# A change to a kernel

A Trainium2 kernel in raw Bass. Each change is traced through the code before it is run; then its result is given, and at the end why.

## The inputs

The reference program's inputs, by name, type and shape:

~~~text
x: float32 [256, 512]
src: int32 [4352]
dst: int32 [4352]
edge_weight: float32 [4352]
L0_gnn_W: float32 [512, 512]
L0_gnn_b: float32 [512]
L0_mix_W_qkv: float32 [512, 1536]
L0_mix_random_matrix: float32 [64, 32]
L0_mix_W_out: float32 [512, 512]
L0_mix_b_out: float32 [512]
L0_ffn_Wg: float32 [512, 8]
L0_ffn_bg: float32 [8]
L0_ffn_W1: float32 [8, 512, 64]
L0_ffn_b1: float32 [8, 64]
L0_ffn_W2: float32 [8, 64, 512]
L0_ffn_b2: float32 [8, 512]
L1_gnn_weight: float32 [512, 512]
L1_gnn_bias: float32 [512]
L1_mix_w_qkv: float32 [1536, 512]
L1_mix_b_qkv: float32 [1536]
L1_mix_w_proj: float32 [512, 512]
L1_mix_b_proj: float32 [512]
L1_mix_w_feat: float32 [256, 512]
L1_ffn_ln1_g: float32 [512]
L1_ffn_ln1_b: float32 [512]
L1_ffn_Wr: float32 [512, 64]
L1_ffn_codebook: float32 [64, 64]
L1_ffn_W1: float32 [64, 512, 64]
L1_ffn_b1: float32 [64, 64]
L1_ffn_W2: float32 [64, 64, 512]
L1_ffn_b2: float32 [64, 512]
L1_ffn_Ws1: float32 [512, 1024]
L1_ffn_bs1: float32 [1024]
L1_ffn_Ws2: float32 [1024, 512]
L1_ffn_bs2: float32 [512]
L1_ffn_ffln_g: float32 [512]
L1_ffn_ffln_b: float32 [512]
L1_ffn_Wf1: float32 [512, 64]
L1_ffn_bf1: float32 [64]
L1_ffn_Wf2: float32 [64, 512]
L1_ffn_bf2: float32 [512]
~~~

## The kernel

This version passes the check below. Parts that the changes do not touch are left out, as marked.

~~~python
from contextlib import ExitStack
import numpy as np
import concourse.bass as bass
from concourse import mybir
ALU = mybir.AluOpType
ACT = mybir.ActivationFunctionType
F32 = mybir.dt.float32
F32R = mybir.dt.float32r
F16 = mybir.dt.float16
I32 = mybir.dt.int32
U32 = mybir.dt.uint32
P = 128
T = 256
D = 512
NT = T // P
KT = D // P
# ... lines 17 to 21 left out
E0 = 8
E1 = 64
DFF = 64
# ... lines 25 to 41 left out
SLOTS = 4
RAWS = 4
UNSPLIT = 2
V0, GNN0, OUT0, UP0, DOWN0, GNN1, K1, Q1, V1, PROJ1, FFN1 = range(11)
# ... lines 46 to 56 left out
BODY = 4
LAPS = (len(FFN1_ORDER) - STEADY) // BODY
assert SLOTS == BODY and RAWS == BODY
def at(n, lap, step):
    return n if lap is None else lap * step + n
def raw_index(i):
# ... lines 63 to 69 stand in the diff
SMALL = HD + KT * E0
ST_FEAT, ST_RF = 0, KT * M1
# ... lines 72 to 81 stand in the diff
    "bn": LN, "mv": LN, "var": LN, "rstd": LN, "xn": NORMS,
    "turned": NORMS, "hi": CUTS, "lo": CUTS,
# ... lines 84 to 90 stand in the diff
    stage, _, what = name.rpartition("_")
    before = 0
    for other, times in SERIES.get(what, ()):
        if other == stage:
            return f"all_{what}", before
        before += times
    return name, 0
def nth(name, n):
    return series(name)[1] + n
# ... lines 100 to 105 left out
def gnn_kernel(nc, x, edges, stream, cols, small, bg, rows0, rows1, codebook, b2_0, b2_1, wf2, out):
    with ExitStack() as ctx:
# ... lines 108 to 110 left out
        def sem(name):
            name = series(name)[0]
            if name not in sems:
                sems[name] = ctx.enter_context(nc.semaphore(name))
            return sems[name]
        bank = [ctx.enter_context(nc.psum_tensor(f"bank{i}", [P, 512], F32)) for i in range(8)]
        raw = sb("raw", [P, RAWS, 2048])
        w_hi = [sb(f"w_hi{i}", [P, 2048], F32R) for i in range(SLOTS)]
        w_lo = [sb(f"w_lo{i}", [P, 2048], F32R) for i in range(SLOTS)]
# ... lines 120 to 123 left out
        xn = sb("xn", [P, NT, D])
        xT_hi = sb("xT_hi", [P, 1024], F32R)
        xT_lo = sb("xT_lo", [P, 1024], F32R)
# ... lines 127 to 130 left out
        wide_hi = sb("wide_hi", [P, 2048], F32R)
        wide_lo = sb("wide_lo", [P, 2048], F32R)
# ... lines 133 to 137 left out
        fb = sb("fb", [P, 1024])
        adj_hi = sb("adj_hi", [P, 2, 512], F32R)
        adj_lo = sb("adj_lo", [P, 2, 512], F32R)
        sel = sb("sel", [P, (GROUPS - SHARED_GROUPS) * P], F16)
        rows = sb("rows", [P, 3, D])
        colsb = sb("colsb", [P, COLS])
        smr = sb("small_raw", [P, SMALL])
        b2s = sb("b2s", [E1 + 1, D])
        wf2s = sb("wf2s", [P, D])
        cbs = sb("cbs", [64, E1])
        bgs = sb("bgs", [P, E0])
        ident = sb("ident", [P, P])
# ... lines 150 to 155 left out
        ones = sb("ones", [P, P], F32R)
# ... lines 157 to 168 left out
        lg = sb("logits", [P, NT, E1])
# ... lines 170 to 172 left out
        topf = sb("topf", [P, NT, 8])
        wk = sb("wk", [P, NT, 8])
        comb = sb("comb", [P, NT, P])
        comb2 = xn[:, 1, 0:NT * P].rearrange("p (n e) -> p n e", n=NT)
        combT = blockmask
        combT16 = iota[:, 0:T // 2].bitcast(F16)
        rT = xn[0:64, 0, 0:T]
        iota2 = smr[:, 0:64].bitcast(F16)
# ... lines 181 to 195 left out
        def tile_of(t, tt):
            return t[:, 0:KT * T].rearrange("p (k t) -> p k t", k=KT)[:, :, tt * P:(tt + 1) * P]
        def tile_of_bank(b):
            return bank[b][:, :].rearrange("p (k t) -> p k t", k=KT)
        def values(t, tt, at=0, to=D // 2):
# ... lines 201 to 207 left out
        def _(sp):
            sp.dma_start(edge_i[:, 2, :], edges[:, 2, :]).then_inc(sem("ew_in"), 16)
            for tt in range(NT):
                sp.dma_start(xs[:, tt, :], x[tt * P:(tt + 1) * P, :]).then_inc(sem(f"x{tt}_in"), 16)
            def load(r, lap=None):
                if r >= RAWS + UNSPLIT:
                    sp.wait_ge(sem("raw_used"), at(r - RAWS - UNSPLIT + 1, lap, BODY))
                elif r >= RAWS:
                    sp.wait_ge(sem("fold_done"), nth("fold_done", 2 * (r - RAWS) + 2))
                sp.dma_start(raw[:, r % RAWS, :], stream[at(r, lap, BODY)]).then_inc(sem(f"raw_in{r % RAWS}"), 16)
            sp.dma_start(smr[:, :], small).then_inc(sem("small_in"), 16)
            load(0)
# ... lines 220 to 226 stand in the diff
            sp.dma_start(cbs[:, :], codebook).then_inc(sem("codebook_in"), 16)
            sp.dma_start(rows[:, 0:2, :], rows1[0:2, :].partition_broadcast(P)).then_inc(sem("rows1_in"), 16)
            steady = N_RAW - LAPS * BODY
            for r in range(3, steady):
                load(r)
                if r == 10:
                    sp.wait_ge(sem("o_done"), nth("o_done", 2))
                    sp.dma_start(rows[:, ROW_V1, :], rows1[ROW_V1, :].partition_broadcast(P))\
                      .then_inc(sem("v1_row_in"), 16)
                if r == 14:
                    sp.wait_ge(sem("ffn0_out"), 2)
                    sp.dma_start(b2s[0:E1, :], b2_1).then_inc(sem("b2_1_in"), 16)
                    sp.wait_ge(sem("wf2_zero"), 1)
                    sp.dma_start(wf2s[64:P, :], wf2).then_inc(sem("wf2_in"), 16)
                    sp.dma_start(wf2s[0:1, :], rows1[4:5, :]).then_inc(sem("wf2_in"), 16)
# ... lines 242 to 244 left out
            sp.wait_ge(sem("y_done"), 2)
            sp.dma_start(out[0:P, :], xs[:, 0, :]).then_inc(sem("stored"), 16)
            for h in range(2):
                a = slice(h * 256, (h + 1) * 256)
                sp.wait_ge(sem("y_done"), 3 + h)
                sp.dma_start(out[P:2 * P, a], xs[:, 1, a]).then_inc(sem("stored"), 16)
            sp.wait_ge(sem("stored"), 16 * 3)
        @block.gpsimd
        def _(pool):
            pool.memset(mhalf[:, :], -0.5).then_inc(sem("mhalf_made"), 1)
            pool.memset(ident[:, :], 0.0).then_inc(sem("zeroed"), 1)
# ... lines 256 to 272 left out
            def base1():
                pool.wait_ge(sem("rows1_in"), 16)
                for n, row in enumerate((ROW_GNN1, ROW_PROJ1)):
                    for tt in range(NT):
# ... lines 277 to 280 left out
                        pool.tensor_tensor(base[:, tt, :], (base if n else xs)[:, tt, :], rows[:, row, :],
                                           ALU.add).then_inc(sem("base1"), 1)
# ... lines 283 to 295 left out
            pool.memset(fb[0:64, 0:T], 1.0).then_inc(sem("f2_ones"), 1)
            rsqrt("ln5")
        def weights_ready(eng, i, lap=None):
            eng.wait_ge(sem("raw_used"), at(raw_index(i) - UNSPLIT + 1, lap, BODY))
        @block.tensor
        def _(pe):
# ... lines 302 to 305 left out
            def early(o, parts, late, first=True):
                for k, (a_hi, a_lo, b_hi, b_lo) in enumerate(parts):
                    pe.matmul(o, a_hi, b_hi, start=(first and k == 0), stop=False)
                    if late == "a":
                        pe.matmul(o, a_hi, b_lo, start=False, stop=False)
                    else:
                        pe.matmul(o, a_lo, b_hi, start=False, stop=False)
            def after_low(o, parts, late, event, n):
                pe.wait_ge(sem(event), nth(event, n))
                for k, (a_hi, a_lo, b_hi, b_lo) in enumerate(parts):
                    x, y = (a_lo, b_hi) if late == "a" else (a_hi, b_lo)
                    ins = pe.matmul(o, x, y, start=False, stop=(k == len(parts) - 1))
                return ins
            def grouped(o, parts, late, event, n, first=True):
                early(o, parts, late, first)
                return after_low(o, parts, late, event, n)
            def token_parts(t_hi, t_lo, i, tt):
                return [(t_hi[:, kt * T + tt * P:kt * T + (tt + 1) * P], t_lo[:, kt * T + tt * P:kt * T + (tt + 1) * P],
                         w_hi[i % SLOTS][:, kt * D:(kt + 1) * D], w_lo[i % SLOTS][:, kt * D:(kt + 1) * D])
                        for kt in range(KT)]
            def keep_clock(n, b, operand):
                for _ in range(n):
                    pe.matmul(bank[b][:, :], operand[:, 0:P], operand[:, 0:512], start=True, stop=True)
            def turn(tag, tt, halved=False):
                pe.wait_ge(sem(f"{tag}_xn"), nth(f"{tag}_xn", tt + 1))
                for kt in range(KT):
                    b = bank[(4 if halved and kt >= KT // 2 else 6) + tt]
                    ins = pe.transpose(b[:, kt * P:(kt + 1) * P], xn[:, tt, kt * P:(kt + 1) * P], ident[:, :])
                ins.then_inc(sem(f"{tag}_turned"), 1)
# ... lines 335 to 431 left out
            for tt in range(NT):
                for h in range(2):
                    a = slice(tt * P, (tt + 1) * P)
                    pe.matmul(bank[3][:, 384 + 2 * tt:386 + 2 * tt], adj_hi[:, h, a], ones[:, 0:2], start=(h == 0), stop=False)
                    ins = pe.matmul(bank[3][:, 384 + 2 * tt:386 + 2 * tt], adj_lo[:, h, a], ones[:, 0:2], start=False,
                                    stop=(h == 1))
            ins.then_inc(sem("deg_done"), 1)
            pe.wait_ge(sem("pr_b_lo"), nth("pr_b_lo", 1))
            aggregate("agg0_done", 0, 0)
# ... lines 441 to 451 stand in the diff
                    .then_inc(sem("o_done"), 1)
            def spread(tag, g, n, lap=None):
                if g:
                    pe.wait_ge(sem(f"{tag}_act_lo"), at(nth(f"{tag}_act_lo", 2 * g - 2), lap, BODY))
                units = sel[:, n * P:(n + 1) * P] if lap is None else sel[:, bass.ds(lap * (2 * P) + n * P, P)]
                pe.matmul(bank[6 + g % 2][:, 0:T], units, combT16[:, :], start=True, stop=True)\
                  .then_inc(sem(f"{tag}_spread"), 1)
            def up_part(tag, i, g, j, mm):
                for kt in range(KT):
                    a = slice(kt * D + (2 * j + mm) * P, kt * D + (2 * j + mm + 1) * P)
                    b = slice(kt * T, (kt + 1) * T)
                    ins = mm3(bank[2 + j][:, mm * T:(mm + 1) * T], w_hi[i % SLOTS][:, a],
                              w_lo[i % SLOTS][:, a], xT_hi[:, b], xT_lo[:, b], kt == 0, kt == KT - 1)
                if mm == 1:
                    ins.then_inc(sem(f"{tag}_up"), 1)
            def up_half(tag, i, g, j, lap=None):
                weights_ready(pe, i, lap)
                if g:
                    pe.wait_ge(sem(f"{tag}_act"), at(nth(f"{tag}_act", 4 * g - 2 + 2 * j), lap, 2 * BODY))
# ... lines 471 to 482 left out
            def down(tag, i, g, lap=None):
                weights_ready(pe, i, lap)
                for j in range(2):
                    pe.wait_ge(sem(f"{tag}_act_lo"), at(nth(f"{tag}_act_lo", 2 * g + j + 1), lap, BODY))
# ... lines 487 to 489 left out
                    ins.then_inc(sem(f"{tag}_down"), 1)
            def last_down(tag, i, g, b2_in, experts):
                weights_ready(pe, i)
                pe.wait_ge(sem(b2_in), 16)
                pe.wait_ge(sem("shared_in"), 16)
# ... lines 495 to 511 stand in the diff
                pe.wait_ge(sem("ln1_full"), tt + 1)
# ... lines 513 to 551 stand in the diff
            turn("ln2", 0)
            pe.wait_ge(sem("ln2_hi"), nth("ln2_hi", 1))
            early(bank[0][:, :], first, "a")
            turn("ln2", 1)
            after_low(bank[0][:, :], first, "a", "ln2_lo", 1).then_inc(sem("s_done"), 1)
            pe.wait_ge(sem("ln2_hi"), nth("ln2_hi", 2))
            pe.wait_ge(sem("x2"), 2)
            grouped(bank[1][:, :], token_parts(xT_hi, xT_lo, GNN1, 1), "a", "ln2_lo", 2).then_inc(sem("s_done"), 1)
# ... lines 560 to 687 left out
        def _(act):
# ... lines 689 to 691 left out
            def high_block(i, lap=None):
                r = raw_index(i)
                act.wait_ge(sem(f"raw_in{r % RAWS}"), at(nth(f"raw_in{r % RAWS}", 16 * (r // RAWS + 1)), lap, 16))
                if i >= SLOTS:
                    event, n = last_use(i - SLOTS)
                    act.wait_ge(sem(event), at(nth(event, n), lap, BODY))
                act.activation(w_hi[i % SLOTS][:, :], raw[:, r % RAWS, :], ACT.Copy).then_inc(sem("hi_cut"), 1)
            def high_static():
                r = RAW_STATIC
                act.wait_ge(sem("static_scaled"), 1)
                act.activation(st_hi[:, :], raw[:, r % RAWS, 0:STATIC], ACT.Copy).then_inc(sem("static_hi_cut"), 1)
            def high(tag, o, i, wait, n, scale=1.0):
                act.wait_ge(sem(wait), nth(wait, n))
                act.activation(o, i, ACT.Copy, scale=scale).then_inc(sem(f"{tag}_hi"), 1)
            def high_turned(tag, o, tt):
                high(tag, tile_of(o, tt), tile_of_bank(6 + tt), f"{tag}_turned", tt + 1)
# ... lines 708 to 722 left out
            for j in range(ET):
# ... lines 724 to 738 left out
                if j == 21:
                    high("q", qf_hi[:, :], fb[:, 0:512], "q_f", 1)
                if j == 22:
                    elu_exp("k", fb[:, 512:1024], xn[:, 0, :])
                if j == 23:
                    high("k", kf_hi[:, :], xn[:, 1, :], "k_f", 1)
                if j in (25, 29):
# ... lines 746 to 752 stand in the diff
                high("adj", adj_hi[:, h, :], bank[h][:, :], "hot_used", ET)
            high("kv", wide_hi[:, 0:2 * ZW], fb[:, 0:2 * ZW], "ksums", 2)
            high("pr_b", pr_hi[:, D:2 * D], bank[7][:, :], "g_b_done", 1)
            high_block(3)
            for tt in range(NT):
                high_turned("z", v_hi, tt)
# ... lines 759 to 761 left out
            for tt in range(NT):
                act.wait_ge(sem("ln1_turned"), nth("ln1_turned", tt + 1))
                act.activation(tile_of(fb, tt), tile_of_bank(6 + tt), ACT.Copy).then_inc(sem("ln1_full"), 1)
                high_turned("ln1", xT_hi, tt)
            for tt in range(NT):
                act.wait_ge(sem("negmax0"), tt + 1)
                act.activation(pe_[:, tt, 0:E0], lg[:, tt, 0:E0], ACT.Exp, bias=wk[:, tt, 0:1],
                               accum_out=wk[:, tt, 1:2]).then_inc(sem("sum0"), 1)
            def hidden(tag, func, g, col, lap=None):
                for j in range(2):
                    act.wait_ge(sem(f"{tag}_up"), at(nth(f"{tag}_up", 2 * g + j + 1), lap, BODY))
                    if g:
                        act.wait_ge(sem(f"{tag}_act_lo"), at(nth(f"{tag}_act_lo", 2 * g - 1 + j), lap, BODY))
                    for mm in range(2):
                        c = col + 4 * g + 2 * j + mm
                        bias = colsb[:, c:c + 1] if lap is None else colsb[:, bass.ds(lap * 8 + c, 1)]
# ... lines 778 to 785 stand in the diff
                high_turned("ln2", xT_hi, tt)
            high_block(8)
            for tt in range(NT):
                high("sup", pr_hi[:, tt * D:(tt + 1) * D], bank[tt][:, :], "s_done", tt + 1)
            for name, n, f, sq in (("k1", 0, fa, flat(xn)), ("q1", 1, fb, fa)):
                for h in range(2):
                    a = slice(h * 512, (h + 1) * 512)
                    high(name, wide_hi[:, n * 1024 + h * 512:n * 1024 + (h + 1) * 512], f[:, a], f"{name}_f",
# ... lines 794 to 825 left out
            act.activation(rT[:, :], bank[4][0:64, 0:T], ACT.Copy).then_inc(sem("rT"), 1)
# ... lines 827 to 830 left out
            for tt in range(NT):
                act.wait_ge(sem("negmax1"), tt + 1)
                act.activation(wk[:, tt, 2:4], top[:, tt, 0:2], ACT.Exp, bias=wk[:, tt, 0:1],
                               accum_out=wk[:, tt, 1:2]).then_inc(sem("sum1"), 1)
# ... lines 835 to 855 left out
        def _(dve):
            def stats(tag, tile, tt, event, n):
# ... lines 858 to 862 left out
                if tag == "ln3":
                    dve.tensor_scalar(ve2[:, tt:tt + 1], mv[:, tt, 1:2], 1.0 + LN_EPS, LN_EPS * LN_EPS, ALU.mult,
                                      ALU.add).then_inc(sem("normed_var"), 1)
# ... lines 866 to 871 left out
            def low(tag, o, i, hi, n=1):
                dve.wait_ge(sem(f"{tag}_hi"), nth(f"{tag}_hi", n))
                dve.tensor_tensor(o, i, f32(hi), ALU.subtract).then_inc(sem(f"{tag}_lo"), 1)
            def low_turned(tag, lo, hi, tt):
                low(tag, tile_of(lo, tt), tile_of_bank(6 + tt), tile_of(hi, tt), tt + 1)
# ... lines 877 to 890 left out
            for tt in range(NT):
                dve.tensor_copy(values(v_hi, tt, D // 2, VW), ones32[:, 0:1].unsqueeze(2).to_broadcast([P, 2, 2]))
                dve.tensor_scalar(values(v_lo, tt, D // 2, VW), ones32[:, 0:1].unsqueeze(2).to_broadcast([P, 2, 2]),
                                  0.0, None, ALU.mult).then_inc(sem("value_ones"), 1)
# ... lines 895 to 902 left out
            def hot_source(j):
                if j >= HOTS:
                    dve.wait_ge(sem("hot_used"), j - HOTS + 1)
                dve.tensor_scalar(hots[j % HOTS][:, T:2 * T], iota[:, :], edge_f[:, 0, j:j + 1], None,
                                  ALU.is_equal).then_inc(sem("hot_src"), 1)
# ... lines 908 to 923 left out
            for j in range(ET):
# ... lines 925 to 931 left out
                    stats("ln0", x_tiles[j - 3], j - 3, f"x{j - 3}_in", 16)
                if j in (5, 6):
                    normalize("ln0", x_tiles[j - 5], j - 5, xn_tiles[j - 5])
# ... lines 935 to 938 left out
                if j == 27:
                    dve.wait_ge(sem("heads_made"), 1)
                    dve.wait_ge(sem("pcol_made"), 1)
                    dve.tensor_scalar(blockmask[:, :], blockmask[:, :], pcol[:, 1:2], None,
                                      ALU.is_equal).then_inc(sem("blockmask"), 1)
                if j == 28:
# ... lines 945 to 947 left out
                    dve.tensor_scalar(pcol[64:P, 2:3], pcol[64:P, 0:1], -64.0, None, ALU.add).then_inc(sem("pmod"), 1)
                    dve.wait_ge(sem("pmod"), 1)
                    dve.tensor_scalar(sel[:, :], sel[:, :], pcol[:, 2:3], pcol[:, 3:4], ALU.is_equal,
                                      ALU.mult).then_inc(sem("sel_made"), 1)
# ... lines 952 to 956 left out
                if j == 21:
                    dve.wait_ge(sem("q_exp"), 1)
                    dve.scalar_tensor_tensor(out=fb[:, 0:512], in0=bank[2][:, :], scalar=0.0, in1=fa[:, 512:1024],
                                             op0=ALU.max, op1=ALU.add).then_inc(sem("q_f"), 1)
                if j == 22:
                    dve.wait_ge(sem("k_done"), nth("k_done", 1))
                    dve.tensor_scalar(fb[:, 512:1024], bank[3][:, :], 0.0, None, ALU.min).then_inc(sem("k_min"), 1)
                    low("q", qf_lo[:, :], fb[:, 0:512], qf_hi[:, :])
                if j == 23:
                    dve.wait_ge(sem("k_exp"), 1)
                    dve.scalar_tensor_tensor(out=xn[:, 1, :], in0=bank[3][:, :], scalar=0.0, in1=xn[:, 0, :],
                                             op0=ALU.max, op1=ALU.add).then_inc(sem("k_f"), 1)
                if j == 24:
                    low("k", kf_lo[:, :], xn[:, 1, :], kf_hi[:, :])
                if j in (26, 30):
# ... lines 972 to 978 stand in the diff
            dve.wait_ge(sem("blockmask"), 1)
            dve.wait_ge(sem("q_lo"), nth("q_lo", 1))
            for m in range(2):
                dve.tensor_tensor(fb[:, m * ZW:m * ZW + 256], bank[2 + m][:, 0:256], blockmask[:, :],
                                  ALU.mult).then_inc(sem("kv_f"), 1)
                dve.tensor_tensor(fb[:, m * ZW + 256:(m + 1) * ZW], blockmask[:, 0:256:HD],
                                  bank[2 + m][:, 256:257].to_broadcast([P, 4]), ALU.mult).then_inc(sem("ksums"), 1)
# ... lines 986 to 989 left out
            for tt in range(NT):
# ... lines 991 to 993 left out
                for m in range(2):
                    dve.tensor_scalar(nrm[:, tt, 4 * m:4 * m + 4], z_banks[tt][m][:, 256:ZW], NORM_EPS, None,
                                      ALU.add).then_inc(sem("nrm"), 1)
# ... lines 997 to 1008 left out
            for tt in range(NT):
                low_turned("z", v_lo, v_hi, tt)
            dve.wait_ge(sem("degr"), 1)
            for tt in range(NT):
                dve.wait_ge(sem("agg0_done"), nth("agg0_done", tt + 1))
                dve.scalar_tensor_tensor(out=base[:, tt, :], in0=bank[tt][:, :], scalar=degr[:, tt:tt + 1],
# ... lines 1015 to 1029 stand in the diff
                dve.wait_ge(sem(f"top{n}"), nth(f"top{n}", tt + 1))
                dve.tensor_scalar(wk[:, tt, 0:1], top[:, tt, 0:1], -1.0, None, ALU.mult).then_inc(sem(f"negmax{n}"), 1)
                dve.max_index(topi[:, tt, :], top[:, tt, :], lg[:, tt, 0:w]).then_inc(sem(f"topi{n}"), 1)
                dve.wait_ge(sem(f"topi{n}"), nth(f"topi{n}", tt + 1))
                dve.tensor_copy(topf[:, tt, 0:k], topi[:, tt, 0:k]).then_inc(sem(f"topf{n}"), 1)
            def spread_halves(n, b):
                dve.wait_ge(sem(f"comb{n}_turned"), nth(f"comb{n}_turned", 1))
                dve.tensor_scalar(combT16[64:P, :], b[64:P, 0:T], LO_SCALE, None, ALU.mult)\
                   .then_inc(sem(f"comb{n}_hi"), 1)
                dve.tensor_copy(combT16[0:64, :], b[0:64, 0:T])
                dve.wait_ge(sem(f"comb{n}_hi"), nth(f"comb{n}_hi", 1))
                dve.scalar_tensor_tensor(out=combT16[64:P, :], in0=b[64:P, 0:T], scalar=LO_SCALE,
                                         in1=combT16[64:P, :], op0=ALU.mult, op1=ALU.subtract)\
                   .then_inc(sem(f"comb{n}_16"), 1)
                if n:
# ... lines 1045 to 1065 stand in the diff
                    o = slice((g % 2) * 1024 + j * 512, (g % 2) * 1024 + (j + 1) * 512)
                    dve.wait_ge(sem(f"{tag}_act"), at(nth(f"{tag}_act", 4 * g + 2 * j + 2), lap, 2 * BODY))
                    if g:
                        dve.wait_ge(sem(f"{tag}_act_lo"), at(nth(f"{tag}_act_lo", 2 * g - 1 + j), lap, BODY))
                    if routed:
                        n = g - (SHARED_GROUPS if tag == "ffn1" else 0)
                        dve.wait_ge(sem(f"{tag}_spread"), at(nth(f"{tag}_spread", n + 1), lap, BODY // 2))
                        dve.tensor_tensor(fb[:, a].rearrange("p (m t) -> p m t", m=2),
                                          fa[:, a].rearrange("p (m t) -> p m t", m=2),
                                          bank[6 + g % 2][:, 0:T].unsqueeze(1).to_broadcast([P, 2, T]), ALU.mult)\
                           .then_inc(sem(f"{tag}_scaled"), 1)
                        dve.wait_ge(sem(f"{tag}_scaled"), at(nth(f"{tag}_scaled", 2 * n + j + 1), lap, BODY))
                    else:
                        dve.tensor_scalar(wide_hi[:, o], fa[:, a], SHARED_SCALE, None, ALU.mult)\
                           .then_inc(sem(f"{tag}_act_hi"), 1)
                        dve.wait_ge(sem(f"{tag}_act_hi"), nth(f"{tag}_act_hi", 2 * g + j + 1))
                        dve.scalar_tensor_tensor(out=wide_lo[:, o], in0=fa[:, a], scalar=SHARED_SCALE,
                                                 in1=f32(wide_hi[:, o]), op0=ALU.mult, op1=ALU.subtract)\
                           .then_inc(sem(f"{tag}_act_lo"), 1)
                        continue
                    if g >= 2:
                        dve.wait_ge(sem(f"{tag}_down"), at(nth(f"{tag}_down", 2 * (g - 2) + j + 1), lap, BODY))
                    dve.tensor_copy(wide_hi[:, o], fb[:, a]).then_inc(sem(f"{tag}_act_hi"), 1)
# ... lines 1089 to 1095 stand in the diff
            dve.tensor_tensor(f1_raw, f1_raw, colsb[:, COL_FF_G:COL_FF_G + KT].unsqueeze(2).to_broadcast([P, KT, 64]),
                              ALU.mult).then_inc(sem("static_scaled"), 1)
# ... lines 1098 to 1103 stand in the diff
                stats("ln2", x_tiles[tt], tt, "x2", tt + 1)
                if tt == 1:
                    low_turned("ln2", xT_lo, xT_hi, 0)
                normalize("ln2", x_tiles[tt], tt, xn_tiles[tt])
            low_turned("ln2", xT_lo, xT_hi, 1)
# ... lines 1109 to 1114 left out
            def negative_norms(n, name):
                dve.wait_ge(sem(f"{name}_norm"), 1)
                dve.tensor_scalar(nrm[:, n, 0:2], bank[7][:, 8 * n:8 * n + 2], -0.5, None,
                                  ALU.mult).then_inc(sem(f"{name}_nb"), 1)
            for name, n, f, sq, col in (("k1", 0, fa, flat(xn), COL_BK), ("q1", 1, fb, fa, COL_BQ)):
                for h in range(2):
                    dve.wait_ge(sem(f"{name}_done"), nth(f"{name}_done", h + 1))
                    for mm in range(2):
                        m = 2 * h + mm
                        dve.tensor_scalar(f[:, m * T:(m + 1) * T], bank[2 + 2 * n + h][:, mm * T:(mm + 1) * T],
                                          colsb[:, col + m:col + m + 1], None, ALU.add).then_inc(sem(f"{name}_f"), 1)
# ... lines 1126 to 1130 left out
                dve.tensor_tensor(sq[:, 0:512], sq[:, 0:512], sq[:, 512:1024], ALU.add).then_inc(sem(f"{name}_sum"), 1)
                dve.wait_ge(sem(f"{name}_sum"), 1)
                dve.tensor_tensor(sq[:, 0:T], sq[:, 0:T], sq[:, T:2 * T], ALU.add).then_inc(sem(f"{name}_sum"), 1)
# ... lines 1134 to 1167 left out
            for tt in range(NT):
                dve.wait_ge(sem("agg1_done"), nth("agg1_done", tt + 1))
                dve.wait_ge(sem("base1"), 4)
                dve.tensor_tensor(base[:, tt, :], bank[tt][:, :], base[:, tt, :], ALU.add).then_inc(sem("mixed1"), 1)
            dve.wait_ge(sem("denr1"), 1)
            def affine(tag, g, b, tt):
                dve.wait_ge(sem(f"{tag}_turned"), nth(f"{tag}_turned", tt + 1))
                for kt in range(KT // 2):
                    dve.tensor_scalar(fb[:, kt * T + tt * P:kt * T + (tt + 1) * P],
                                      bank[6 + tt][:, kt * P:(kt + 1) * P], colsb[:, g + kt:g + kt + 1],
                                      colsb[:, b + kt:b + kt + 1], ALU.mult, ALU.add).then_inc(sem(f"{tag}_affine"), 1)
            for tt in range(NT):
# ... lines 1180 to 1187 left out
                dve.tensor_scalar(xn[:, tt, :], xs[:, tt, :], mv[:, tt, 0:1], rstd2[:, tt:tt + 1], ALU.subtract,
                                  ALU.mult).then_inc(sem("ln4_xn"), 1)
            affine("ln4", COL_LN_G, COL_LN_B, 1)
            for tt in range(NT):
                low("ln4", tile_of(xT_lo, tt), tile_of(fb, tt), tile_of(xT_hi, tt), tt + 1)
            for tt in range(NT):
                dve.wait_ge(sem("ln3_rstd"), nth("ln3_rstd", tt + 1))
                dve.tensor_scalar(gain[:, tt:tt + 1], rstd[:, tt:tt + 1], 1.0, None, ALU.add)
                dve.tensor_scalar(shift[:, tt:tt + 1], mv[:, tt, 0:1], rstd[:, tt:tt + 1], -1.0, ALU.mult,
                                  ALU.mult).then_inc(sem("shift"), 1)
            low_block(11)
            dve.wait_ge(sem("lg1_done"), nth("lg1_done", 1))
            dve.tensor_scalar(lg[:, :, :], bank[5][:, 0:NT * E1].rearrange("p (t e) -> p t e", t=NT), 1.0 / TEMP,
                              None, ALU.mult).then_inc(sem("lg1"), 1)
# ... lines 1202 to 1204 left out
            for tt in range(NT):
                dve.wait_ge(sem("sum1"), tt + 1)
                dve.reciprocal(wk[:, tt, 4:5], wk[:, tt, 1:2]).then_inc(sem("score1"), 1)
# ... lines 1208 to 1212 left out
                for k, c in enumerate((comb, comb2)):
                    dve.tensor_scalar(c[:, tt, :], iota2[:, :], topf[:, tt, k:k + 1], wk[:, tt, 5 + k:6 + k],
                                      ALU.is_equal, ALU.mult).then_inc(sem("picked"), 1)
                dve.wait_ge(sem("picked"), 2 * tt + 2)
                dve.tensor_tensor(comb[:, tt, :], comb[:, tt, :], comb2[:, tt, :], ALU.add).then_inc(sem("comb1"), 1)
# ... lines 1218 to 1235 left out
            def residual(tt):
                dve.wait_ge(sem("base2"), 2)
                dve.tensor_tensor(base[:, tt, :], base[:, tt, :], bank[tt][:, :], ALU.add).then_inc(sem("base3"), 1)
# ... lines 1239 to 1244 left out
                normalize("ln5", bank[tt][:, :], tt, xn_tiles[tt])
            low_turned("ln5", xT_lo, xT_hi, 1)
            residual(1)
            for n, (b, tt, c0, c1) in enumerate(((4, 0, 0, D // 2), (3, 0, D // 2, D), (5, 1, 0, D // 2),
# ... lines 1249 to 1251 left out
                dve.tensor_tensor(xs[:, tt, c0:c1], bank[b][:, 0:c1 - c0], base[:, tt, c0:c1],
                                  ALU.add).then_inc(sem("y_done"), 1)
def blocks_of(m):
    return m.reshape(KT, P, -1).transpose(1, 0, 2).reshape(P, -1)
def interleaved(m):
    e, h, c = m.shape
    return m.reshape(e, h // UNITS, UNITS, c).transpose(1, 0, 2, 3).reshape(e * h, c)
def kernel(**inputs):
    import concourse.bacc as bacc
    from concourse.bass_utils import run_bass_kernel_spmd
    w = {k: np.asarray(v) for k, v in inputs.items()}
# ... lines 1263 to 1269 stand in the diff
    for kind, g in FFN1_ORDER:
        if g < SHARED_GROUPS:
            blocks.append(ws1[:, g * D:(g + 1) * D] if kind == "up" else ws2[g * D:(g + 1) * D])
        else:
            e = slice((g - SHARED_GROUPS) * D // DFF, (g - SHARED_GROUPS + 1) * D // DFF)
            blocks.append(interleaved(w1[e].transpose(0, 2, 1)).T if kind == "up" else interleaved(w2[e]))
    static = np.zeros((P, 2048), np.float32)
    static[:, ST_FEAT:ST_RF] = blocks_of(w["L1_mix_w_feat"].T)
    static[:, ST_RF:ST_RF + KT * P] = blocks_of(np.concatenate([w["L1_ffn_Wr"], w["L1_ffn_Wf1"]], 1))
# ... lines 1279 to 1287 stand in the diff
        cols[:, at:at + v.shape[1]] = v
    cols[64:P, COL_BF1] = w["L1_ffn_bf1"]
    small = np.zeros((P, SMALL), np.float32)
    small[0:HD, 0:FD] = small[HD:P, FD:HD] = w["L0_mix_random_matrix"]
    small[:, SM_WG:] = blocks_of(w["L0_ffn_Wg"])
    arrays = {
# ... lines 1294 to 1300 stand in the diff
        "wf2": w["L1_ffn_Wf2"],
    }
    arrays = {k: np.ascontiguousarray(v) for k, v in arrays.items()}
    nc = bacc.Bacc("TRN2", target_bir_lowering=False, num_devices=1)
    aps = {k: nc.dram_tensor(k, v.shape, mybir.dt.from_np(v.dtype), kind="ExternalInput").ap()
# ... lines 1306 to 1310 left out
~~~

## The check

Each version is built for the chip and then run in the instruction-level simulator with its race detector on. The run must end, and the outputs must be finite and agree with the reference within bounds. A version can fail by a data race, a semaphore race, a deadlock, NaN or inf, wrong values, a read of memory that it has not written, or a refusal by the build. The simulator fills memory that was never written with NaN and refuses most reads of bytes that still belong to an earlier tile. The race detector takes semaphore waits and drains, with what follows from them, as order. Queue order serves between TensorE's matmuls and transposes, except in the row-tile case below; on another engine it does not order a compute instruction's write after an earlier compute instruction's read, whatever the distance. It also counts as data races, when nothing orders them, two engines on one PSUM bank and 32-partition quadrant, reads included; two matmuls from different row tiles of one tiling mode into one bank and quadrant; and two Pool instructions in which different Q7 cores both read or both write the same 16 partitions, the cores being counted from each operand's start partition. A wait on an engine's compute instruction covers its earlier compute instructions. Most reads of SBUF or PSUM bytes last written under another tensor's name are refused, padding included.

## Change 1, to the kernel above

~~~diff
--- before.py
+++ after.py
@@ -63,7 +63,7 @@
     return UNSPLIT + i + (1 if i >= STATIC_AT else 0)
 RAW_STATIC = UNSPLIT + STATIC_AT
 N_RAW = UNSPLIT + BLOCKS + 1
-COL_B1_0, COL_LN_G, COL_LN_B, COL_FF_G, COL_FF_B, COL_BK, COL_BQ, COL_B1 = 0, 4, 8, 12, 16, 20, 24, 28
+COL_LN_G, COL_LN_B, COL_FF_G, COL_FF_B, COL_BK, COL_BQ, COL_B1 = 0, 4, 8, 12, 16, 20, 24
 COL_BF1 = COL_B1 + 4 * GROUPS
 COLS = COL_BF1 + 1
 SM_R, SM_WG = 0, HD
@@ -72,10 +72,11 @@
 STATIC = ST_RF + KT * P
 ROW_GNN1, ROW_PROJ1 = 0, 1
 ROW_V1 = 2
-NORMS = (("ln0", 2), ("z", 2), ("ln1", 2), ("ln2", 2), ("ln4", 2), ("ln5", 2))
+UNIT_ROW = 32
+NORMS = (("ln0", 2), ("z", 2), ("ln1", 2), ("h0", 2), ("ln2", 2), ("ln4", 2), ("ln5", 2))
 LN = (("ln0", 2), ("ln1", 2), ("ln2", 2), ("ln3", 2), ("ln5", 2))
 CUTS = (("ln0", 2), ("fold", 4), ("q", 1), ("k", 1), ("v", 2), ("rows", 1), ("pr_a", 1), ("adj", 2), ("kv", 1), ("pr_b", 1),
-        ("z", 2), ("ln1", 2),
+        ("z", 2), ("ln1", 2), ("h0", 2),
         ("ln2", 2), ("sup", 2), ("k1", 2), ("q1", 2), ("kp", 1), ("v1", 2), ("qp", 1), ("kv1", 2), ("y1", 2),
         ("ln4", 2), ("ln5", 2))
 SERIES = {
@@ -84,7 +85,7 @@
     "f": (("q", 1), ("k", 1), ("kv", 2), ("k1", 4), ("q1", 4), ("v1", 2)),
     "done": (("fold", 4), ("q", 1), ("k", 1), ("v", 2), ("g_a", 1), ("kv", 1), ("g_b", 1), ("z", 2),
              ("agg0", 2), ("o", 2),
-             ("lg0", 1), ("s", 2), ("k1", 2), ("q1", 2), ("v1", 2), ("ksum1", 1),
+             ("lg0", 2), ("s", 2), ("k1", 2), ("q1", 2), ("v1", 2), ("ksum1", 1),
              ("kv1", 2), ("p1", 2), ("r", 1), ("lg1", 1)),
 }
 def series(name):
@@ -220,7 +221,7 @@
             sp.dma_start(bgs[:, :], bg[0, :].partition_broadcast(P)).then_inc(sem("bg_in"), 16)
             load(1)
             sp.dma_start(colsb[:, :], cols).then_inc(sem("cols_in"), 16)
-            sp.dma_start(rows[0:2, ROW_V1, :], rows0).then_inc(sem("rows0_in"), 16)
+            sp.dma_start(rows[0:UNIT_ROW + 1, ROW_V1, :], rows0).then_inc(sem("rows0_in"), 16)
             load(2)
             sp.dma_start(b2s[0:E0, :], b2_0).then_inc(sem("b2_0_in"), 16)
             sp.dma_start(b2s[E1:E1 + 1, :], rows1[3:4, :]).then_inc(sem("shared_in"), 16)
@@ -441,11 +442,13 @@
             for tt in range(NT):
                 turn("z", tt)
             aggregate("agg0_done", 0, 1)
+            def row_sum(b, k):
+                pe.matmul(b[:, :], ones[k, :], wide_hi[k, 1024:1024 + D], start=True, stop=False)
+                pe.matmul(b[:, :], ones[k, :], wide_lo[k, 1024:1024 + D], start=False, stop=False)
             weights_ready(pe, OUT0)
             pe.wait_ge(sem("rows_lo"), nth("rows_lo", 1))
             for tt in range(NT):
-                pe.matmul(bank[2 + tt][:, :], ones[0:2, :], wide_hi[0:2, 1024:1024 + D], start=True, stop=False)
-                pe.matmul(bank[2 + tt][:, :], ones[0:2, :], wide_lo[0:2, 1024:1024 + D], start=False, stop=False)
+                row_sum(bank[2 + tt], slice(0, 2))
             for tt in range(NT):
                 pe.wait_ge(sem("z_hi"), nth("z_hi", tt + 1))
                 grouped(bank[2 + tt][:, :], token_parts(v_hi, v_lo, OUT0, tt), "a", "z_lo", tt + 1, False)\
@@ -495,17 +498,15 @@
                 pe.wait_ge(sem(f"comb{tag[-1]}_T"), 1)
                 def biases(tt):
                     pe.matmul(bank[tt][:, :], combT[0:experts, tt * P:(tt + 1) * P], b2s[0:experts, :],
-                              start=(g == 0), stop=False)
+                              start=False, stop=False)
                 biases(0)
                 for tt in range(NT):
                     for m in range(KT):
                         if tt == 0 and m % 2 == 0:
-                            if m and g == 0:
-                                biases(1)
                             pe.wait_ge(sem(f"{tag}_act_lo"), nth(f"{tag}_act_lo", 2 * g + m // 2 + 1))
                         ins = down_part(i, g, tt, m, False, m == KT - 1)
                     ins.then_inc(sem(f"{tag}_out"), 1)
-                    if tt == 0 and g:
+                    if tt == 0:
                         biases(1)
             pe.wait_ge(sem("mixed0"), NT)
             def logits0(tt):
@@ -513,39 +514,54 @@
                 for kt in range(KT):
                     a = slice(kt * T + tt * P, kt * T + (tt + 1) * P)
                     b = slice(SM_WG + kt * E0, SM_WG + (kt + 1) * E0)
-                    ins = pe.matmul(bank[4][:, 8 + tt * 8:16 + tt * 8], fb[:, a], smr[:, b], start=(kt == 0),
+                    ins = pe.matmul(bank[(4, 1)[tt]][:, 8:16], fb[:, a], smr[:, b], start=(kt == 0),
                                     stop=(kt == KT - 1))
-                return ins
+                ins.then_inc(sem("lg0_done"), 1)
+            pe.wait_ge(sem("x1"), 1)
+            row_sum(bank[2], slice(UNIT_ROW, UNIT_ROW + 1))
             pe.wait_ge(sem("cols_in"), 16)
             pe.wait_ge(sem(f"raw_in{RAW_STATIC % RAWS}"), nth(f"raw_in{RAW_STATIC % RAWS}", 16 * (RAW_STATIC // RAWS + 1)))
-            keep_clock(9, 0, adj_hi[:, 0, :])
-            turn("ln1", 0)
             for kt in range(KT):
                 a = slice(ST_RF + kt * P, ST_RF + (kt + 1) * P)
                 ins = pe.matmul(bank[4][:, 0:1], raw[:, RAW_STATIC % RAWS, a], colsb[:, COL_FF_B + kt:COL_FF_B + kt + 1],
                                 start=(kt == 0), stop=(kt == KT - 1))
             ins.then_inc(sem("shift_done"), 1)
+            keep_clock(4, 0, adj_hi[:, 0, :])
+            turn("ln1", 0)
+            logits0(0)
+            weights_ready(pe, UP0)
+            units = [token_parts(xT_hi, xT_lo, UP0, tt) for tt in range(NT)]
+            pe.wait_ge(sem("ln1_hi"), nth("ln1_hi", 1))
+            early(bank[2][:, :], units[0], "a", False)
             turn("ln1", 1)
-            logits0(0)
-            logits0(1).then_inc(sem("lg0_done"), 1)
-            weights_ready(pe, UP0)
+            after_low(bank[2][:, :], units[0], "a", "ln1_lo", 1).then_inc(sem("ffn0_up"), 1)
             pe.wait_ge(sem("x1"), 2)
+            row_sum(bank[3], slice(UNIT_ROW, UNIT_ROW + 1))
+            logits0(1)
             pe.wait_ge(sem("ln1_hi"), nth("ln1_hi", 2))
-            first = [(w_hi[UP0 % SLOTS][:, kt * D:kt * D + P], w_lo[UP0 % SLOTS][:, kt * D:kt * D + P],
-                      xT_hi[:, kt * T:(kt + 1) * T], xT_lo[:, kt * T:(kt + 1) * T]) for kt in range(KT)]
-            early(bank[2][:, 0:T], first, "b")
-            after_low(bank[2][:, 0:T], first, "b", "ln1_lo", 2)
-            up_part("ffn0", UP0, 0, 0, 1)
-            for tt in range(NT):
+            early(bank[3][:, :], units[1], "a", False)
+            turn("h0", 0)
+            after_low(bank[3][:, :], units[1], "a", "ln1_lo", 2).then_inc(sem("ffn0_up"), 1)
+            def expert_bias(tt):
                 pe.wait_ge(sem("comb0"), tt + 1)
-                ins = pe.transpose(bank[5][:, tt * P:(tt + 1) * P], comb[:, tt, :], ident[:, :])
-            ins.then_inc(sem("comb0_turned"), 1)
-            up_part("ffn0", UP0, 0, 1, 0)
-            pe.wait_ge(sem("comb0_16"), 1)
-            pe.wait_ge(sem("sel_made"), 1)
-            spread("ffn0", 0, 0)
-            up_part("ffn0", UP0, 0, 1, 1)
-            last_down("ffn0", DOWN0, 0, "b2_0_in", E0)
+                if tt:
+                    pe.wait_ge(sem("comb0_T"), tt)
+                pe.transpose(bank[5][0:E0, 0:P], comb[:, tt, 0:E0], ident[:, :]).then_inc(sem("comb0_turned"), 1)
+                pe.wait_ge(sem("comb0_T"), tt + 1)
+                pe.matmul(bank[tt][:, :], combT[0:E0, tt * P:(tt + 1) * P], b2s[0:E0, :], start=True, stop=False)
+            weights_ready(pe, DOWN0)
+            pe.wait_ge(sem("b2_0_in"), 16)
+            units = [[(wide_hi[:, m * T + tt * P:m * T + (tt + 1) * P], wide_lo[:, m * T + tt * P:m * T + (tt + 1) * P],
+                       w_hi[DOWN0 % SLOTS][:, m * D:(m + 1) * D], w_lo[DOWN0 % SLOTS][:, m * D:(m + 1) * D])
+                      for m in range(KT)] for tt in range(NT)]
+            expert_bias(0)
+            pe.wait_ge(sem("h0_hi"), nth("h0_hi", 1))
+            early(bank[0][:, :], units[0], "a", False)
+            turn("h0", 1)
+            after_low(bank[0][:, :], units[0], "a", "h0_lo", 1).then_inc(sem("ffn0_out"), 1)
+            expert_bias(1)
+            pe.wait_ge(sem("h0_hi"), nth("h0_hi", 2))
+            grouped(bank[1][:, :], units[1], "a", "h0_lo", 2, False).then_inc(sem("ffn0_out"), 1)
             pe.wait_ge(sem("x2"), 1)
             weights_ready(pe, GNN1)
             first = token_parts(xT_hi, xT_lo, GNN1, 0)
@@ -746,7 +762,7 @@
                     tt = (j - 25) // 4
                     high("v", values(v_hi, tt), halves(bank[4 + tt]), "v_done", tt + 1)
                 if j == 30:
-                    high("rows", wide_hi[0:2, 1024:1024 + D], rows[0:2, ROW_V1, :], "rows0_in", 16)
+                    high("rows", wide_hi[0:UNIT_ROW + 1, 1024:1024 + D], rows[0:UNIT_ROW + 1, ROW_V1, :], "rows0_in", 16)
                 if j == 31:
                     high("pr_a", pr_hi[:, 0:D], bank[6][:, :], "g_a_done", 1)
             for h in range(2):
@@ -778,8 +794,11 @@
                         act.activation(fa[:, j * 512 + mm * T:j * 512 + (mm + 1) * T],
                                        bank[2 + j][:, mm * T:(mm + 1) * T], func,
                                        bias=bias).then_inc(sem(f"{tag}_act"), 1)
+            for tt in range(NT):
+                act.wait_ge(sem("comb0_turned"), tt + 1)
+                act.activation(combT[0:E0, tt * P:(tt + 1) * P], bank[5][0:E0, 0:P], ACT.Copy).then_inc(sem("comb0_T"), 1)
+                high_turned("h0", wide_hi, tt)
             act.wait_ge(sem("cols_in"), 16)
-            hidden("ffn0", ACT.Relu, 0, COL_B1_0)
             high_static()
             high_block(7)
             for tt in range(NT):
@@ -972,7 +991,8 @@
                     tt = (j - 26) // 4
                     low("v", values(v_lo, tt), halves(bank[4 + tt]), values(v_hi, tt), tt + 1)
                 if j == 31:
-                    low("rows", wide_lo[0:2, 1024:1024 + D], rows[0:2, ROW_V1, :], wide_hi[0:2, 1024:1024 + D])
+                    low("rows", wide_lo[0:UNIT_ROW + 1, 1024:1024 + D], rows[0:UNIT_ROW + 1, ROW_V1, :],
+                        wide_hi[0:UNIT_ROW + 1, 1024:1024 + D])
                 if j == 32:
                     low("pr_a", pr_lo[:, 0:D], bank[6][:, :], pr_hi[:, 0:D])
             dve.wait_ge(sem("kv_done"), nth("kv_done", 1))
@@ -1015,15 +1035,17 @@
                                          in1=xs[:, tt, :], op0=ALU.mult, op1=ALU.add).then_inc(sem("mixed0"), 1)
             low_block(3)
             low_block(4)
+            def low_ln1(tt):
+                dve.wait_ge(sem("ln1_full"), tt + 1)
+                low("ln1", tile_of(xT_lo, tt), tile_of(fb, tt), tile_of(xT_hi, tt), tt + 1)
             for tt in range(NT):
                 dve.wait_ge(sem("o_done"), nth("o_done", tt + 1))
                 dve.wait_ge(sem("mixed0"), tt + 1)
                 dve.tensor_tensor(xs[:, tt, :], bank[2 + tt][:, :], base[:, tt, :], ALU.add).then_inc(sem("x1"), 1)
                 stats("ln1", x_tiles[tt], tt, "x1", tt + 1)
+                if tt == 1:
+                    low_ln1(0)
                 normalize("ln1", x_tiles[tt], tt, xn_tiles[tt])
-            for tt in range(NT):
-                dve.wait_ge(sem("ln1_full"), tt + 1)
-                low("ln1", tile_of(xT_lo, tt), tile_of(fb, tt), tile_of(xT_hi, tt), tt + 1)
             def select(n, tt, k):
                 w = (E0, E1)[n]
                 dve.max(top[:, tt, :], lg[:, tt, 0:w]).then_inc(sem(f"top{n}"), 1)
@@ -1045,21 +1067,36 @@
                     dve.memset(combT[E1:E1 + 1, :], SHARED_SCALE)
                 dve.tensor_copy(combT[0:64, :], b[0:64, 0:T]).then_inc(sem(f"comb{n}_T"), 1)
             dve.wait_ge(sem("bg_in"), 16)
-            dve.wait_ge(sem("lg0_done"), nth("lg0_done", 1))
-            dve.tensor_tensor(lg[:, :, 0:E0], bank[4][:, 8:24].rearrange("p (t e) -> p t e", t=NT),
-                              bgs[:, :].unsqueeze(1).to_broadcast([P, NT, E0]), ALU.add).then_inc(sem("lg0"), 1)
-            dve.wait_ge(sem("lg0"), 1)
             dve.wait_ge(sem("iota2_made"), 1)
-            for tt in range(NT):
+            def gate_pick(tt):
+                dve.wait_ge(sem("lg0_done"), nth("lg0_done", tt + 1))
+                dve.tensor_tensor(lg[:, tt, 0:E0], bank[(4, 1)[tt]][:, 8:16], bgs[:, :],
+                                  ALU.add).then_inc(sem("lg0"), 1)
+                dve.wait_ge(sem("lg0"), tt + 1)
                 select(0, tt, 1)
-            for tt in range(NT):
+            def gate_weight(tt):
                 dve.wait_ge(sem("sum0"), tt + 1)
                 dve.reciprocal(wk[:, tt, 2:3], wk[:, tt, 1:2]).then_inc(sem("score0"), 1)
                 dve.wait_ge(sem("score0"), tt + 1)
                 dve.wait_ge(sem("topf0"), tt + 1)
-                dve.tensor_scalar(comb[:, tt, :], iota2[:, :], topf[:, tt, 0:1], wk[:, tt, 2:3], ALU.is_equal,
+                dve.tensor_scalar(comb[:, tt, 0:E0], iota2[:, 0:E0], topf[:, tt, 0:1], wk[:, tt, 2:3], ALU.is_equal,
                                   ALU.mult).then_inc(sem("comb0"), 1)
-            spread_halves(0, bank[5])
+            def gated_units(tt):
+                dve.wait_ge(sem("ffn0_up"), tt + 1)
+                dve.wait_ge(sem("comb0"), tt + 1)
+                dve.wait_ge(sem("ln1_turned"), nth("ln1_turned", tt + 1))
+                dve.scalar_tensor_tensor(out=xn[:, tt, :].rearrange("p (e c) -> p e c", e=E0),
+                                         in0=bank[2 + tt][:, :].rearrange("p (e c) -> p e c", e=E0), scalar=0.0,
+                                         in1=comb[:, tt, 0:E0].unsqueeze(2).to_broadcast([P, E0, DFF]),
+                                         op0=ALU.max, op1=ALU.mult).then_inc(sem("h0_xn"), 1)
+            gate_pick(0)
+            low_ln1(1)
+            gate_weight(0)
+            gated_units(0)
+            gate_pick(1)
+            gate_weight(1)
+            low_turned("h0", wide_lo, wide_hi, 0)
+            gated_units(1)
             def hidden(tag, g, routed, lap=None):
                 for j in range(2):
                     a = slice(j * 512, (j + 1) * 512)
@@ -1089,7 +1126,6 @@
                     dve.wait_ge(sem(f"{tag}_act_hi"), at(nth(f"{tag}_act_hi", 2 * g + j + 1), lap, BODY))
                     dve.tensor_tensor(wide_lo[:, o], fb[:, a], f32(wide_hi[:, o]), ALU.subtract)\
                        .then_inc(sem(f"{tag}_act_lo"), 1)
-            hidden("ffn0", 0, True)
             dve.wait_ge(sem("shift_done"), 1)
             dve.wait_ge(sem("cols_in"), 16)
             f1_raw = raw[:, RAW_STATIC % RAWS, ST_RF:ST_RF + KT * P].rearrange("p (k c) -> p k c", k=KT)[:, :, 64:P]
@@ -1098,6 +1134,7 @@
             dve.tensor_tensor(colsb[64:P, COL_BF1:COL_BF1 + 1], colsb[64:P, COL_BF1:COL_BF1 + 1], bank[4][64:P, 0:1],
                               ALU.add).then_inc(sem("f1_bias"), 1)
             low_block(5)
+            low_turned("h0", wide_lo, wide_hi, 1)
             for tt in range(NT):
                 dve.wait_ge(sem("ffn0_out"), tt + 1)
                 dve.tensor_tensor(xs[:, tt, :], bank[tt][:, :], xs[:, tt, :], ALU.add).then_inc(sem("x2"), 1)
@@ -1263,7 +1300,7 @@
     qkv0, qkv1 = w["L0_mix_W_qkv"], w["L1_mix_w_qkv"]
     blocks = [
         qkv0[:, 0:D].T, qkv0[:, D:2 * D].T, qkv0[:, 2 * D:], w["L0_gnn_W"].T, w["L0_mix_W_out"],
-        interleaved(w["L0_ffn_W1"].transpose(0, 2, 1)).T, interleaved(w["L0_ffn_W2"]), w["L1_gnn_weight"],
+        w["L0_ffn_W1"].transpose(1, 0, 2).reshape(D, E0 * DFF), w["L0_ffn_W2"].reshape(E0 * DFF, D), w["L1_gnn_weight"],
         qkv1[0:D].T, qkv1[D:2 * D].T, qkv1[2 * D:].T, w["L1_mix_w_proj"].T,
     ]
     ws1, ws2, w1, w2 = w["L1_ffn_Ws1"], w["L1_ffn_Ws2"], w["L1_ffn_W1"], w["L1_ffn_W2"]
@@ -1279,9 +1316,10 @@
     packed = [blocks_of(b) for b in blocks]
     packed.insert(RAW_STATIC, static)
     cols = np.zeros((P, COLS), np.float32)
-    b1_0 = interleaved(w["L0_ffn_b1"][:, :, None])
+    rows0 = np.zeros((UNIT_ROW + 1, D), np.float32)
+    rows0[0], rows0[1], rows0[UNIT_ROW] = w["L0_gnn_b"], w["L0_mix_b_out"], w["L0_ffn_b1"].reshape(E0 * DFF)
     b1 = np.concatenate([interleaved(b[:, :, None]) for b in w["L1_ffn_b1"].reshape(-1, D // DFF, DFF)])
-    for at, v in ((COL_B1_0, b1_0), (COL_LN_G, w["L1_ffn_ln1_g"]), (COL_LN_B, w["L1_ffn_ln1_b"]),
+    for at, v in ((COL_LN_G, w["L1_ffn_ln1_g"]), (COL_LN_B, w["L1_ffn_ln1_b"]),
                   (COL_FF_G, w["L1_ffn_ffln_g"]), (COL_FF_B, w["L1_ffn_ffln_b"]), (COL_BK, w["L1_mix_b_qkv"][0:D]),
                   (COL_BQ, w["L1_mix_b_qkv"][D:2 * D]), (COL_B1, w["L1_ffn_bs1"]), (COL_B1 + 8, b1)):
         v = v.reshape(-1, P).T
@@ -1294,7 +1332,7 @@
         "x": w["x"], "edges": np.stack([w["src"].reshape(P, ET), w["dst"].reshape(P, ET),
                                         w["edge_weight"].reshape(P, ET).view(np.int32)], 1), "stream": np.stack(packed), "cols": cols, "small": small,
         "bg": w["L0_ffn_bg"].reshape(1, E0),
-        "rows0": np.stack([w["L0_gnn_b"], w["L0_mix_b_out"]]),
+        "rows0": rows0,
         "rows1": np.stack([w["L1_gnn_bias"], w["L1_mix_b_proj"], w["L1_mix_b_qkv"][2 * D:], w["L1_ffn_bs2"],
                            w["L1_ffn_bf2"]]),
         "codebook": w["L1_ffn_codebook"].T, "b2_0": w["L0_ffn_b2"], "b2_1": w["L1_ffn_b2"],
~~~

### Trace

1. The hunks, in order.
- Constants: COL_B1_0 goes and columns shift down by 4. UNIT_ROW = 32 arrives. "h0" joins NORMS and CUTS, and lg0_done grows to 2.
- SP: the rows0 load becomes 33 partitions of rows[:, ROW_V1].
- PE: row_sum(b, k) is added; last_down loses its g == 0 cases; logits0 uses bank 4 then bank 1. Layer-0 FFN is token-major: banks 2/3 for up, 6/7 for h0 transposes, 5 for gate transposes, 0/1 for down.
- ACT: 33-row "rows" cut; combT copies and h0 cuts replace hidden("ffn0").
- DVE: 33-row low cut, low_ln1, gate_pick, gate_weight, gated_units, h0 low cuts.
- Host: W1, W2 and b1 are laid out expert-major; rows0 is [33, 512].

2. Host layouts. The old interleaved(W1.transpose(0,2,1)) implies W1 is (E, D, DFF). transpose(1,0,2).reshape(D, 512) puts column e*64+c at expert e, unit c. W2.reshape(512, D) and b1.reshape(512) use the same order, and so does the DVE view "p (e c) -> p e c". Output rows for b2 are combT[0:E0], one row per expert. The orders agree.

3. Row 32: who writes it? rows0 is zero-filled except rows 0, 1 and 32, and all 33 are loaded. ACT writes wide_hi[0:33, 1024:1536] after rows0_in and DVE writes wide_lo after rows_hi. PE has waited rows_lo before OUT0. Are the bytes overwritten before the second use? The kv cut writes 0:2*ZW, and z_banks[..][:, 256:ZW] with four norms gives ZW = 260, so 0:520. The h0 cuts write tile_of, columns 0:1024. Neither reaches 1024. The v1 reload of rows[:, ROW_V1] waits o_done 2, which follows rows_lo. The bytes live.

4. Different row tiles: row_sum(bank[2], 0:2) runs on row tile 0, and row_sum(bank[2], 32:33) on row tile 32, in one bank. Queue order alone would not do. The second waits x1 >= 1; DVE increments x1 after waiting o_done 1, whose matmul follows the first row_sum. Bank 3 waits x1 >= 2 likewise, through o_done 2. The same waits cover DVE's PSUM reads of banks 2 and 3.

5. Accumulation flags. row_sum starts with start=True over the full bank and all four quadrants; early(..., False) adds hi*hi and hi*lo; after_low adds lo*hi. expert_bias does the same for banks 0/1. The Trainium skill's PSUM page says start clears a bank's bits and not its data: bank 4 gets the shift group first (column 0), closed, then logits0(0) at 8:16. Column 0 keeps its data for f1_bias. Nothing is lost there.

6. Shared semaphores must follow the table. xn on DVE: ln1 1, 2, h0 1, 2, ln2. turned on PE: turn ln1 0, ln1 1, h0 0, h0 1, ln2. hi on ACT: ln1 two, h0 two, ln2. lo on DVE: low_ln1(0), low_ln1(1), h0 0, h0 1, ln2. done on PE: o 2, lg0 1, lg0 2, s. Each matches its entry in SERIES, each from one engine.

7. Deadlock, first tile. PE turns ln1 0 after x1 1 and ln1_xn 1. ACT gives ln1_full 1 and ln1_hi 1. DVE's low_ln1(0), placed before normalize 1, needs just those. PE runs logits0(0), waits UP0 (low_block(3), earlier on DVE), runs early, then turn ln1 1 on ln1_xn 2; after_low finds ln1_lo 1, giving ffn0_up 1. ACT then gives ln1_full 2 and ln1_hi 2.

8. Gate. DVE gate_pick(0) takes lg0_done 1; low_ln1(1) takes ln1_full 2; gate_weight(0) takes sum0 1 from negmax0 1. gated_units(0) takes ffn0_up 1 and gives h0_xn 1. PE meanwhile does row_sum(bank 3), logits0(1) giving lg0_done 2, early, turn h0 0, then ln1_lo 2 giving ffn0_up 2. ACT needs negmax0 2 before any comb copy: gate_pick(1) has lg0_done 2 already, so no cycle.

9. Down half. expert_bias(0): comb0 1, transpose, comb0_turned 1; ACT copies and gives comb0_T 1, then h0_hi 1 on h0_turned 1. DVE: gate_weight(1), low h0 0, gated_units(1), h0_xn 2. PE: early, turn h0 1, after_low, ffn0_out 1. expert_bias(1) needs comb0_T 2, from ACT after h0_hi 1. The last grouped waits h0_lo 2. DVE reaches it through shift_done, static_scaled and low_block(5). ACT's static cut comes after both h0 cuts, but DVE does not wait for it. The blocks 5 and 6 high cuts fall in unseen lines before this region: the printed lines after it go from high_static to high_block(7).

10. Bank overlaps. Bank 4: DVE reads after lg0_done 1, and PE does not write it again until after x2. Bank 1: gate_pick(1) reads before comb0 2, which expert_bias(1) awaits. Bank 5: the second transpose waits comb0_T 1. Bank 6: turn h0 0 waits h0_xn 1, which follows low_ln1(1), which waited ln1_hi 2, so ACT has left banks 6 and 7. Bank 7: h0_xn 2 is later still. Banks 6/7 for ln2: ln2_xn comes after both h0 low cuts. keep_clock and expert_bias(0) write bank 0 after mixed0 2. All ordered.

11. SBUF reuse. gated_units overwrites xn[:, tt] that PE transposed; `dve.wait_ge(sem("ln1_turned"), ...)` closes that. ln2 normalize overwrites xn after ffn0_out, later than turn h0. combT (blockmask) is written by ACT after comb0_turned, behind DVE's mask reads. comb columns 0:8 are written before being read; nothing in layer 0 reads the rest. b2_1 loads over b2s after ffn0_out 2, past both bias matmuls.

12. Operand rules. gated_units has one PSUM input, one SBUF broadcast [P, 8, 64] and an immediate: legal for VectorE. The transpose [128, 8] to bank[5][0:8, 0:128] is fp32 throughout. ones[32:33] starts at partition 32, an allowed row tile. relu times gate, then W2, plus gate*b2 keeps the mathematics.

13. Removed waits. sel_made is no longer waited by PE, but the sel write at j == 28 precedes DVE's x1 and later increments that PE awaits. comb0_16 has no remaining use. ACT's cols_in wait stays. combT16 (iota) is now first written in layer 1; DVE's hot reads were consumed through hot_used, and iota2_made is still waited. last_use for UP0/DOWN0 is not shown; ffn0_up and ffn0_out still total 2 each, the last after all weight reads.

14. Weighing: no fault found on printed lines. The riskiest new access is row_sum at row tile 32 into bank 2, closed by `pe.wait_ge(sem("x1"), 1)`. The remainder is unseen waits on removed ffn0 semaphores and the build's view of a one-row f32r matmul. The forecast is a pass.

Verdict before the run: it passes the check (chance of passing: 83 in 100).

### Result

The version passed the check.

## Why change 1 passed

A near version failed with a data race:

~~~text
PsumBankConflict: PSUM bank conflict (core 0): PE WRITE(bank4) and the earlier DVE READ(bank4) both use PSUM bank 4, partitions 0-31, and nothing orders them: the earlier instruction is DVE instruction #176 and engine PE is only synchronized with DVE instructions through #175.
Prior Instruction I-2299 : DVE TensorTensor wait:S[all_done]>=18 out=[dt.float32@logits_set:[[128, 128], [1, 8]]] in=[dt.float32@bank4_set+8:[[512, 128], [1, 8]], dt.float32@bgs_set:[[8, 128], [1, 8]]] op=AluOpType.add  update:S[lg0]++1
[cut]
~~~

From that version to this one:

~~~diff
--- before.py
+++ after.py
@@ -515,5 +515,5 @@
                     a = slice(kt * T + tt * P, kt * T + (tt + 1) * P)
                     b = slice(SM_WG + kt * E0, SM_WG + (kt + 1) * E0)
-                    ins = pe.matmul(bank[4][:, 8 + tt * 8:16 + tt * 8], fb[:, a], smr[:, b], start=(kt == 0),
+                    ins = pe.matmul(bank[(4, 1)[tt]][:, 8:16], fb[:, a], smr[:, b], start=(kt == 0),
                                     stop=(kt == KT - 1))
                 ins.then_inc(sem("lg0_done"), 1)
@@ -1071,5 +1071,5 @@
             def gate_pick(tt):
                 dve.wait_ge(sem("lg0_done"), nth("lg0_done", tt + 1))
-                dve.tensor_tensor(lg[:, tt, 0:E0], bank[4][:, 8 + tt * 8:16 + tt * 8], bgs[:, :],
+                dve.tensor_tensor(lg[:, tt, 0:E0], bank[(4, 1)[tt]][:, 8:16], bgs[:, :],
                                   ALU.add).then_inc(sem("lg0"), 1)
                 dve.wait_ge(sem("lg0"), tt + 1)
~~~

The easiest place to break is the split gate. `logits0(1)` now issues while DVE may still be in `gate_pick(0)`, reading columns 8:16 of bank 4. Before `logits0(1)`, PE waits for `ln1_xn` 2, `ln1_lo` 1 and `x1` 2. All three come from DVE work ahead of `gate_pick(0)`, so none covers that read. `bank[(4, 1)[tt]][:, 8:16]` keeps it right by sending the second tile to bank 1.

In the near version both tiles used bank 4, at 8:16 and 16:24. Its message names DVE #176, the add that reads `bank4_set+8`, with PE synchronized only through #175. The PE write is likely the first matmul of `logits0(1)`. Disjoint columns do not help: the rule, in the message and on the Trainium skill's PSUM page, goes by bank and 32-partition quadrant.

Bank 1 is free. Its aggregate reads end before `mixed0` 2, which PE awaits. `expert_bias(1)` rewrites it only after `comb0` 2, which follows `gate_pick(1)` on DVE. In the earlier kernel one `lg0_done` followed both logits groups, so DVE read only after both.

On a chip. No chip run of this version is shown, and a pass in the simulator leaves that open.

The trace in hindsight. The forecast was right. Step 10 decided it: bank 4 is not rewritten by PE until after `x2`, and bank 1 is read before `comb0` 2. Step 14 called `row_sum` at row tile 32 the riskiest access; the near run shows the logits bank was the closer one, which step 10 had already closed. No step is stated falsely. Step 9 guessed where the high cuts of blocks 5 and 6 stand, and step 13 left `last_use` open. The pass settles both for the simulator, along with the build's view of the one-row matmul.

To carry over. When one batched PSUM hand-off is split per tile, check whether the producer's next write can meet the consumer's read of the previous tile in the same bank and quadrant, even in other columns. Look for a wait that covers that read, or a separate bank whose own earlier and later users are ordered.
